# A change to a kernel

A Trainium2 kernel in raw Bass. Each change is traced through the code before it is run; then its result is given, and at the end why.

## The inputs

From the reference program:

~~~python
kernel_name = 'mk_dlrm_tower_d1_rec_r8_ea4f64'
~~~

The reference program's inputs, by name, type and shape:

~~~text
dense_ctx: float32 [1024, 16]
ids: int32 [1024, 32]
tbl_0: float32 [1000, 16]
tbl_1: float32 [12500, 16]
tbl_2: float32 [125000, 16]
tbl_3: float32 [12500, 16]
tbl_4: float32 [125000, 16]
tbl_5: float32 [1250, 16]
tbl_6: float32 [1000, 16]
tbl_7: float32 [1000, 16]
tbl_8: float32 [1250, 16]
tbl_9: float32 [125000, 16]
tbl_10: float32 [1000, 16]
tbl_11: float32 [12500, 16]
tbl_12: float32 [125000, 16]
tbl_13: float32 [125000, 16]
tbl_14: float32 [1000, 16]
tbl_15: float32 [1250, 16]
tbl_16: float32 [125000, 16]
tbl_17: float32 [12500, 16]
tbl_18: float32 [125000, 16]
tbl_19: float32 [12500, 16]
tbl_20: float32 [1000, 16]
tbl_21: float32 [12500, 16]
tbl_22: float32 [125000, 16]
tbl_23: float32 [125000, 16]
tbl_24: float32 [125000, 16]
tbl_25: float32 [1000, 16]
tbl_26: float32 [125000, 16]
tbl_27: float32 [1000, 16]
tbl_28: float32 [1250, 16]
tbl_29: float32 [1000, 16]
tbl_30: float32 [125000, 16]
tbl_31: float32 [12500, 16]
W_top1: float32 [208, 512]
b_top1: float32 [512]
W_top2: float32 [512, 256]
b_top2: float32 [256]
W_top3: float32 [256, 1]
L0_rec_W0: float32 [32, 32, 64]
L0_rec_W1: float32 [32, 64, 64]
L0_rec_W2: float32 [32, 64, 64]
~~~

## The kernel

This version passes the check below.

~~~python
from contextlib import ExitStack
import concourse.bass as bass
from concourse import mybir
F32 = mybir.dt.float32
I32 = mybir.dt.int32
U32 = mybir.dt.uint32
ALU = mybir.AluOpType
RELU = mybir.ActivationFunctionType.Relu
SQUARE = mybir.ActivationFunctionType.Square
AX_X = mybir.AxisListType.X
B, M, D = 1024, 32, 16
K = 64
Q = 4
CHUNK = 512
PAIR = 2 * CHUNK
NP = B * D // PAIR
BP = PAIR // D
BC = CHUNK // D
GPP = BP // Q
T = M // Q
ST = 4
XT = 2
QB = 2
RING = 4
POOL_RING = 2
M_BUFS = 3
POOL_FROM = 2
F1, F2 = 512, 256
NCTX = 16
SLOTS = [(1, 0)]
for _p in range(1, NP):
    SLOTS += [(1, _p), (2, _p - 1)]
SLOTS += [(2, NP - 1)]
NS = len(SLOTS)
SLOT_OF = {s: i for i, s in enumerate(SLOTS)}
def v0_units(i):
    return 3 if i >= POOL_FROM else 4
UNIT_BASE = [0]
for _i in range(NS):
    UNIT_BASE.append(UNIT_BASE[-1] + v0_units(_i) + 4)
POOL_SEQ = [("x", 2)]
for _i in range(POOL_FROM, NS):
    POOL_SEQ.append(("u", _i))
    if SLOTS[_i][0] == 1 and SLOTS[_i][1] + 1 < NP:
        POOL_SEQ.append(("x", SLOTS[_i][1] + 1))
POOL_AT = {s: i for i, s in enumerate(POOL_SEQ)}
def build(nc, ids, limits, tables, wa, wb, wd, sel, selt, w1, w2, wt1, bt1, wt2, bt2, wt3, dense, out):
    ctx = ExitStack()
    with ctx:
        def sb(name, shape, dt=F32):
            return ctx.enter_context(nc.sbuf_tensor(name, shape, dt))
        def pb(name, shape):
            return ctx.enter_context(nc.psum_tensor(name, shape, F32))
        def sem(name):
            return ctx.enter_context(nc.semaphore(name))
        x0_dram = nc.dram_tensor("x0_scratch", [NP, 2 * M, PAIR], F32).ap()
        ids_sb = sb("ids_sb", [128, NP * GPP], I32)
        lim_sb = sb("lim_sb", [128, 2])
        rows_sb = sb("rows_sb", [128, NP * GPP], U32)
        gath = [sb(f"gath{i}", [128, GPP, D]) for i in range(2)]
        x0c = [sb(f"x0c{i}", [2 * M, CHUNK]) for i in range(2)]
        x_rep = sb("x_rep", [128, PAIR])
        x_rot = sb("x_rot", [128, XT, PAIR])
        xsq = sb("xsq", [2 * M, CHUNK])
        sums_sq = sb("sums_sq", [128, QB, PAIR])
        m_rep = sb("m_rep", [128, M_BUFS * T, PAIR])
        wa_sb = sb("wa_sb", [128, ST, K])
        wb_sb = sb("wb_sb", [128, ST, K])
        w0_sb = sb("w0_sb", [128, ST, K])
        wd_sb = sb("wd_sb", [2 * M, K])
        wdiag_sb = sb("wdiag_sb", [2 * M, K])
        sel_sb = sb("sel_sb", [2 * M, QB, 128])
        selt_sb = sb("selt_sb", [128, QB, 2 * M])
        w_sb = [None, sb("w1_sb", [128, 2, T, K]), sb("w2_sb", [128, 2, T, K])]
        b1_sb = sb("b1_sb", [128, F1 // 128])
        b2_sb = sb("b2_sb", [128, F2 // 128])
        wt3_sb = sb("wt3_sb", [128, F2 // 128])
        state = [sb(f"state{l}", [128, CHUNK]) for l in range(3)]
        z_sb = [sb(f"z{l}_sb", [128, NP, BC]) for l in range(3)]
        xb = [sb(f"xb{i}", [128, PAIR]) for i in range(2)]
        prod = sb("prod", [128, RING, 2, PAIR])
        prod_pool = sb("prod_pool", [128, POOL_RING, 2, PAIR])
        spare = (NP - 3) % M_BUFS * T
        z01 = m_rep[:, spare, :]
        z2c = m_rep[0:K + NCTX, spare + 1, :]
        wt2_sb = m_rep[:, spare + 2, :].rearrange("p (c f) -> p c f", f=F2)
        wt1a = m_rep[:, spare + 3, 0:F1]
        wt1b = m_rep[0:K + NCTX, spare + 3, F1:2 * F1]
        h1 = prod[:, 0:2, :, :].rearrange("p a b c -> p (a b) c")
        h2 = prod[:, 2, :, :]
        y_sb = prod[0:1, 3, 0, :]
        rep = [pb(f"rep{v}", [128, PAIR]) for v in range(2)]
        acc1 = pb("acc1", [128, CHUNK])
        acc2 = pb("acc2", [128, CHUNK])
        pair_sum = pb("pair_sum", [128, PAIR])
        acc0 = pair_sum[:, 0:CHUNK]
        acc_of = [acc0, acc1, acc2]
        top = [rep[0][:, 0:CHUNK], rep[0][:, CHUNK:PAIR], rep[1][:, 0:CHUNK], rep[1][:, CHUNK:PAIR]]
        ids_in = sem("ids_in")
        w0_in = sem("w0_in")
        w1_in = sem("w1_in")
        w2_in = sem("w2_in")
        top_in = sem("top_in")
        rows_ready = sem("rows_ready")
        w0_summed = sem("w0_summed")
        w0_ready = sem("w0_ready")
        diag_summed = sem("diag_summed")
        diag_ready = sem("diag_ready")
        gathered = [sem(f"gathered{i}") for i in range(2)]
        x0_stored = sem("x0_stored")
        x0c_in = [sem(f"x0c_in{i}") for i in range(2)]
        x_in = sem("x_in")
        m_in = [[sem(f"m_in{i}_{j}") for j in range(T // 2)] for i in range(M_BUFS)]
        sums_ready = sem("sums_ready")
        sq_ready = sem("sq_ready")
        sq_used = sem("sq_used")
        xsq_ready = sem("xsq_ready")
        first_x = sem("first_x")
        first_rep = sem("first_rep")
        l0_done = sem("l0_done")
        rep0_ready = sem("rep0_ready")
        rep1_ready = sem("rep1_ready")
        xb_ready = sem("xb_ready")
        unit_ready = sem("unit_ready")
        unit_used = sem("unit_used")
        pool_ready = sem("pool_ready")
        pool_used = sem("pool_used")
        state_ready = [sem(f"state_ready{l}") for l in range(3)]
        z_ready = [sem(f"z_ready{l}") for l in range(3)]
        z_in = [sem(f"z_in{i}") for i in range(2)]
        top_ready = sem("top_ready")
        top_read = sem("top_read")
        y_ready = sem("y_ready")
        out_done = sem("out_done")
        def after(eng, s, count):
            if count > 0:
                eng.wait_ge(s, count)
        def m_tiles(p, t, n):
            first = p % M_BUFS * T + t
            return m_rep[:, first:first + n, :]
        def m_loaded(eng, p, j):
            eng.wait_ge(m_in[p % M_BUFS][j], 16 * Q * (p // M_BUFS + 1))
        def x_multiplied(eng, p):
            if p < 2:
                eng.wait_ge(first_x, p + 1)
            else:
                eng.wait_ge(pool_ready, POOL_AT[("x", p)] + 1)
        def slot_read(eng, i):
            eng.wait_ge(unit_ready, UNIT_BASE[i + 1])
            if i >= POOL_FROM:
                eng.wait_ge(pool_ready, POOL_AT[("u", i)] + 1)
        block = ctx.enter_context(nc.Block())
        @block.sync
        def _(sp):
            sp.dma_start(ids_sb[:, :], ids).then_inc(ids_in, 16)
            sp.dma_start(lim_sb[:, :], limits).then_inc(ids_in, 16)
            for p in range(NP):
                sp.wait_ge(gathered[p % 2], 16 * GPP * (p // 2 + 1))
                dst = x0_dram[p].rearrange("(again m) c -> again (m c)", again=2).rearrange("again (r c) -> r again c", c=PAIR // Q)
                src = gath[p % 2][:, :, :].rearrange("r g d -> r (g d)")
                sp.dma_start(dst, src[:, None, :].to_broadcast([128, 2, PAIR // Q])).then_inc(x0_stored, 16)
                sp.wait_ge(x0_stored, 16 * (p + 1))
                after(sp, l0_done, p - 1)
                for a in range(2):
                    sp.dma_start(x0c[p % 2][M * a:M * a + M, :],
                                 x0_dram[p, 0:M, CHUNK * a:CHUNK * a + CHUNK]).then_inc(x0c_in[p % 2], 16)
                if p > 0:
                    x_multiplied(sp, p - 1)
                rows = x0_dram[p, 0:1, :]
                src = bass.AP(rows.tensor, rows.offset, [[PAIR, M], [0, Q], [1, PAIR]])
                sp.dma_start(x_rep[:, :], src).then_inc(x_in, 16)
                for t in range(XT):
                    rows = x0_dram[p, 1 + Q * t:2 + Q * t, :]
                    src = bass.AP(rows.tensor, rows.offset, [[PAIR, M], [PAIR, Q], [1, PAIR]])
                    sp.dma_start(x_rot[:, t, :], src).then_inc(x_in, 16)
                if p >= M_BUFS:
                    slot_read(sp, SLOT_OF[(2, p - M_BUFS)])
                for j in range(T // 2):
                    for q in range(Q):
                        m = T * q + 2 * j
                        rows = x0_dram[p, m:m + 1, :]
                        src = bass.AP(rows.tensor, rows.offset, [[0, M], [1, 2 * PAIR]])
                        dst = m_tiles(p, 2 * j, 2)[M * q:M * q + M]
                        sp.dma_start(dst, src).then_inc(m_in[p % M_BUFS][j], 16)
            slot_read(sp, SLOT_OF[(2, NP - 3)])
            for src, dst in ((wt1[0:2 * K, :], wt1a), (wt1[2 * K:3 * K + NCTX, :], wt1b), (wt2, wt2_sb), (wt3, wt3_sb[:, :]),
                             (bt1, b1_sb[:, :]), (bt2, b2_sb[:, :]), (dense, z2c[K:K + NCTX, :])):
                sp.dma_start(dst, src).then_inc(top_in, 16)
            for half in range(2):
                ps = slice(NP // 2 * half, NP // 2 * half + NP // 2)
                for l, dst in ((0, z01[0:K, :]), (1, z01[K:2 * K, :]), (2, z2c[0:K, :])):
                    sp.wait_ge(z_ready[l], ps.stop)
                    v = dst.rearrange("k (p a b) -> k p a b", a=2, b=BC)
                    for a in range(2):
                        sp.dma_start(v[:, ps, a, :], z_sb[l][K * a:K * a + K, ps, :]).then_inc(z_in[half], 16)
            sp.wait_ge(y_ready, Q)
            sp.dma_start(out.rearrange("b one -> one b"), y_sb).then_inc(out_done, 16)
            sp.wait_ge(out_done, 16)
        @block.gpsimd
        def _(pool):
            def gather(p, first, count):
                after(pool, x0_stored, 16 * (p - 1))
                for g in range(first, first + count):
                    pool.indirect_dma_start(
                        out=gath[p % 2][:, g, :], out_offset=None, in_=tables,
                        in_offset=bass.IndirectOffsetOnAxis(ap=rows_sb[:, p * GPP + g:p * GPP + g + 1], axis=0),
                    ).then_inc(gathered[p % 2], 16)
            def product(at, in0, in1):
                if at < POOL_RING:
                    pool.wait_ge(l0_done, at + 1)
                else:
                    pool.wait_ge(pool_used, at - POOL_RING + 1)
                nc.gpsimd.tensor_tensor(prod_pool[:, at % POOL_RING], in0, in1[:, None, :].to_broadcast([128, 2, PAIR]),
                                        ALU.mult).then_inc(pool_ready, 1)
            def layer0_product(p):
                pool.wait_ge(x_in, 16 * (1 + XT) * (p + 1))
                product(POOL_AT[("x", p)], x_rot[:, :, :], x_rep)
            def unit(i):
                l, p = SLOTS[i]
                m_loaded(pool, p, T // 2 - 1)
                pool.wait_ge(xb_ready, i - POOL_FROM + 1)
                product(POOL_AT[("u", i)], m_tiles(p, T - 2, 2), xb[i % 2])
            pool.wait_ge(rows_ready, 1)
            for p in range(3):
                gather(p, 0, GPP)
            gather(3, 0, GPP // 2)
            layer0_product(2)
            gather(3, GPP // 2, GPP // 2)
            for i in range(POOL_FROM, NS):
                l, p = SLOTS[i]
                if l == 1:
                    unit(i)
                    if p + 2 < NP:
                        gather(p + 2, 0, 4)
                    if p + 1 < NP:
                        layer0_product(p + 1)
                    if p + 2 < NP:
                        gather(p + 2, 4, 2)
                else:
                    more = 3 < p + 3 < NP
                    if more:
                        gather(p + 3, 6, 5)
                    unit(i)
                    if more:
                        gather(p + 3, 11, 5)
        @block.vector
        def _(dve):
            dve.wait_ge(ids_in, 32)
            nc.vector.tensor_scalar(rows_sb[:, :], ids_sb[:, :], lim_sb[:, 0:1], lim_sb[:, 1:2],
                                    ALU.min, ALU.add).then_inc(rows_ready, 1)
            dve.wait_ge(w0_in, 5 * 16)
            nc.vector.tensor_tensor(w0_sb[:, 0:XT, :], wa_sb[:, 0:XT, :], wb_sb[:, 0:XT, :], ALU.add)
            nc.vector.tensor_tensor(wa_sb[:, XT:ST, :], wa_sb[:, XT:ST, :], wb_sb[:, XT:ST, :], ALU.add).then_inc(w0_summed, 1)
            dve.wait_ge(w0_summed, 1)
            nc.vector.tensor_scalar(w0_sb[:, XT:ST, :], wa_sb[:, XT:ST, :], 0.5, None, ALU.mult).then_inc(w0_ready, 1)
            dve.wait_ge(diag_summed, 1)
            nc.vector.tensor_tensor(wdiag_sb[:, :], wd_sb[:, :], acc1[0:2 * M, 0:K], ALU.subtract).then_inc(diag_ready, 1)
            def first_layer0(p):
                dve.wait_ge(x_in, 16 * (1 + XT) * (p + 1))
                nc.vector.tensor_tensor(prod_pool[:, p], x_rot[:, :, :], x_rep[:, None, :].to_broadcast([128, XT, PAIR]),
                                        ALU.mult).then_inc(first_x, 1)
            def unit(number, in0, in1):
                after(dve, unit_used, number - RING + 1)
                nc.vector.tensor_tensor(prod[:, number % RING], in0, in1[:, None, :].to_broadcast([128, 2, PAIR]),
                                        ALU.mult).then_inc(unit_ready, 1)
            def sum_d(l, p):
                dve.wait_ge(state_ready[l], p + 1)
                nc.vector.tensor_reduce(out=z_sb[l][:, p, :], in_=state[l][:, :].rearrange("k (b d) -> k b d", d=D),
                                        op=ALU.add, axis=AX_X).then_inc(z_ready[l], 1)
            first_layer0(0)
            dve.wait_ge(state_ready[0], 1)
            for v in range(2):
                for q in range(Q):
                    last = nc.vector.tensor_copy(rep[v][M * q:M * q + M, CHUNK:PAIR], state[0][K + M * v:K + M * v + M, :])
                last.then_inc(first_rep, 1)
            for i, (l, p) in enumerate(SLOTS):
                base, nv = UNIT_BASE[i], v0_units(i)
                if i >= POOL_FROM:
                    dve.wait_ge(xb_ready, i - POOL_FROM + 1)
                else:
                    dve.wait_ge(rep0_ready, i + 1)
                if i == 0:
                    dve.wait_ge(first_rep, 1)
                for u in range(nv):
                    m_loaded(dve, p, u)
                    unit(base + u, m_tiles(p, 2 * u, 2), rep[0])
                    if u == 1 and l == 1:
                        sum_d(0, p)
                dve.wait_ge(rep1_ready, i + 1)
                if i == 0:
                    dve.wait_ge(first_rep, 2)
                for u in range(T // 2):
                    m_loaded(dve, p, u)
                    unit(base + nv + u, m_tiles(p, 2 * u, 2), rep[1])
                    if i == 0 and u == 0:
                        first_layer0(1)
                    if u == 0 and l == 1 and p > 0:
                        sum_d(1, p - 1)
                    if u == 0 and i == NS - 1:
                        sum_d(1, NP - 1)
                    if u == 1 and l == 1 and p > 1:
                        sum_d(2, p - 2)
                    if u == 1 and i == NS - 1:
                        sum_d(2, NP - 2)
            sum_d(2, NP - 1)
            dve.wait_ge(top_ready, 2 * (F1 + F2) // 128 + 1)
            for j in range(2, Q):
                nc.vector.tensor_copy(y_sb[:, B // Q * j:B // Q * j + B // Q],
                                      top[0][M * j:M * j + 1, 0:B // Q]).then_inc(y_ready, 1)
        @block.scalar
        def _(act):
            for src, dst, signal in ((wa, wa_sb[:, :, :], w0_in), (wb, wb_sb[:, :, :], w0_in), (wd, wd_sb[:, :], w0_in),
                                     (selt, selt_sb[:, :, :], w0_in), (sel, sel_sb[:, :, :], w0_in),
                                     (w1, w_sb[1][:, :, :, :], w1_in), (w2, w_sb[2][:, :, :, :], w2_in)):
                act.dma_start(dst, src).then_inc(signal, 16)
            def relu_state(l, p):
                after(act, z_ready[l], p)
                if l < 2 and p > 0:
                    act.wait_ge(rep1_ready, SLOT_OF[(l + 1, p - 1)] + 1)
                nc.scalar.activation(state[l][:, :], acc_of[l][:, :], RELU).then_inc(state_ready[l], 1)
            def relu_slot(i):
                act.wait_ge(unit_used, UNIT_BASE[i + 1])
                if i >= POOL_FROM:
                    act.wait_ge(pool_used, POOL_AT[("u", i)] + 1)
                relu_state(*SLOTS[i])
            def relu0(p):
                act.wait_ge(l0_done, p + 1)
                relu_state(0, p)
            def squares(p):
                act.wait_ge(x0c_in[p % 2], 32 * (p // 2 + 1))
                after(act, l0_done, p)
                nc.scalar.activation(xsq[:, :], x0c[p % 2][:, :], SQUARE).then_inc(xsq_ready, 1)
                for t in range(QB):
                    act.wait_ge(sums_ready, QB * p + t + 1)
                    after(act, sq_used, p)
                    nc.scalar.activation(sums_sq[:, t, :], pair_sum[:, :], SQUARE).then_inc(sq_ready, 1)
            def replicate(i, v, chunks=2):
                l, p = SLOTS[i]
                act.wait_ge(state_ready[l - 1], p + 1)
                for a in range(chunks):
                    for q in range(Q):
                        last = nc.scalar.copy(rep[v][M * q:M * q + M, CHUNK * a:CHUNK * a + CHUNK],
                                              state[l - 1][K * a + M * v:K * a + M * v + M, :])
                last.then_inc(rep1_ready if v else rep0_ready, 1)
            squares(0)
            relu0(0)
            replicate(0, 0, 1)
            replicate(0, 1, 1)
            for i, (l, p) in enumerate(SLOTS):
                if i > 0:
                    act.wait_ge(unit_ready, UNIT_BASE[i])
                    replicate(i, 1)
                    relu_slot(i - 1)
                if l == 1 and p + 1 < NP:
                    squares(p + 1)
                if i == 0:
                    relu0(1)
                if l == 2 and p + 2 < NP:
                    relu0(p + 2)
                if i + 1 < NS:
                    act.wait_ge(unit_ready, UNIT_BASE[i] + v0_units(i))
                    replicate(i + 1, 0)
                    if i + 1 >= POOL_FROM:
                        act.wait_ge(rep0_ready, i + 2)
                        if i - 1 >= POOL_FROM:
                            act.wait_ge(pool_ready, POOL_AT[("u", i - 1)] + 1)
                        nc.scalar.copy(xb[(i + 1) % 2][:, :], rep[0][:, :]).then_inc(xb_ready, 1)
            relu_slot(NS - 1)
            act.wait_ge(top_in, 7 * 16)
            g = 0
            for half in range(2):
                for mt in range(F1 // 128):
                    act.wait_ge(top_ready, g + 1)
                    nc.scalar.activation(h1[:, mt, CHUNK * half:CHUNK * half + CHUNK], top[g % 4], RELU,
                                         bias=b1_sb[:, mt:mt + 1]).then_inc(top_read, 1)
                    g += 1
            for half in range(2):
                for mt in range(F2 // 128):
                    act.wait_ge(top_ready, g + 1)
                    nc.scalar.activation(h2[:, mt, CHUNK * half:CHUNK * half + CHUNK], top[g % 4], RELU,
                                         bias=b2_sb[:, mt:mt + 1]).then_inc(top_read, 1)
                    g += 1
            act.wait_ge(top_ready, g + 1)
            for j in range(2):
                nc.scalar.copy(y_sb[:, B // Q * j:B // Q * j + B // Q],
                               top[0][M * j:M * j + 1, 0:B // Q]).then_inc(y_ready, 1)
        @block.tensor
        def _(pe):
            def pair_sums(p, t):
                n = QB * p + t
                pe.wait_ge(x0c_in[p % 2], 32 * (p // 2 + 1))
                if t == 0:
                    after(pe, state_ready[0], p)
                else:
                    pe.wait_ge(sq_ready, n)
                for a in range(2):
                    last = nc.tensor.matmul(pair_sum[:, CHUNK * a:CHUNK * a + CHUNK], sel_sb[M * a:M * a + M, t, :],
                                            x0c[p % 2][M * a:M * a + M, :], start=True, stop=True)
                last.then_inc(sums_ready, 1)
            def layer0(p):
                pe.wait_ge(sq_ready, QB * p + QB)
                for t in range(QB):
                    for a in range(2):
                        last = nc.tensor.matmul(acc0[K * a:K * a + K, :], w0_sb[:, XT + t, :],
                                                sums_sq[:, t, CHUNK * a:CHUNK * a + CHUNK], start=t == 0, stop=False)
                last.then_inc(sq_used, 1)
                x_multiplied(pe, p)
                at = p if p < 2 else POOL_AT[("x", p)] % POOL_RING
                for t in range(XT):
                    for a in range(2):
                        last = nc.tensor.matmul(acc0[K * a:K * a + K, :], w0_sb[:, t, :],
                                                prod_pool[:, at, t, CHUNK * a:CHUNK * a + CHUNK], start=False, stop=False)
                if p >= 2:
                    last.then_inc(pool_used, 1)
                pe.wait_ge(xsq_ready, p + 1)
                for a in range(2):
                    last = nc.tensor.matmul(acc0[K * a:K * a + K, :], wdiag_sb[M * a:M * a + M, :],
                                            xsq[M * a:M * a + M, :], start=False, stop=True)
                last.then_inc(l0_done, 1)
            def unit(acc, src, ws, start, stop, used):
                for k, w in enumerate(ws):
                    for a in range(2):
                        last = nc.tensor.matmul(acc[K * a:K * a + K, :], w, src[:, k, CHUNK * a:CHUNK * a + CHUNK],
                                                start=start and k == 0, stop=stop and k == 1)
                last.then_inc(used, 1)
            pe.wait_ge(w0_ready, 1)
            for t in range(QB):
                last = nc.tensor.matmul(acc1[0:2 * M, 0:K], selt_sb[:, t, :], w0_sb[:, XT + t, :], start=t == 0, stop=t == QB - 1)
            last.then_inc(diag_summed, 1)
            pair_sums(0, 0)
            pair_sums(0, 1)
            pe.wait_ge(diag_ready, 1)
            layer0(0)
            pe.wait_ge(w1_in, 16)
            pe.wait_ge(w2_in, 16)
            for i, (l, p) in enumerate(SLOTS):
                base, nv = UNIT_BASE[i], v0_units(i)
                acc, w = acc_of[l], w_sb[l]
                pooled = i >= POOL_FROM
                after(pe, state_ready[l], p)
                for n in range(nv + 4):
                    pe.wait_ge(unit_ready, base + n + 1)
                    v, u = (0, n) if n < nv else (1, n - nv)
                    unit(acc, prod[:, (base + n) % RING], [w[:, v, 2 * u + k, :] for k in range(2)],
                         n == 0, not pooled and n == nv + 3, unit_used)
                    if l == 1 and p + 1 < NP:
                        if n == 3:
                            pair_sums(p + 1, 0)
                        if n == 5:
                            pair_sums(p + 1, 1)
                    if i == 0 and n == 6:
                        layer0(1)
                    if l == 2 and p + 2 < NP and n == 0:
                        layer0(p + 2)
                if pooled:
                    at = POOL_AT[("u", i)]
                    pe.wait_ge(pool_ready, at + 1)
                    unit(acc, prod_pool[:, at % POOL_RING], [w[:, 0, T - 2 + k, :] for k in range(2)], False, True, pool_used)
            pe.wait_ge(top_in, 7 * 16)
            g = 0
            for half in range(2):
                pe.wait_ge(z_in[half], 6 * 16)
                cols = slice(CHUNK * half, CHUNK * half + CHUNK)
                for mt in range(F1 // 128):
                    f = slice(128 * mt, 128 * mt + 128)
                    after(pe, top_read, g - 3)
                    nc.tensor.matmul(top[g % 4], wt1a[:, f], z01[:, cols], start=True, stop=False)
                    nc.tensor.matmul(top[g % 4], wt1b[:, f], z2c[:, cols], start=False, stop=True).then_inc(top_ready, 1)
                    g += 1
            for half in range(2):
                cols = slice(CHUNK * half, CHUNK * half + CHUNK)
                for mt in range(F2 // 128):
                    pe.wait_ge(top_read, max(g - 3, (half + 1) * (F1 // 128)))
                    for kt in range(F1 // 128):
                        last = nc.tensor.matmul(top[g % 4], wt2_sb[:, kt, 128 * mt:128 * mt + 128], h1[:, kt, cols],
                                                start=kt == 0, stop=kt == F1 // 128 - 1)
                    last.then_inc(top_ready, 1)
                    g += 1
            pe.wait_ge(top_read, g)
            for kt in range(F2 // 128):
                for j in range(Q):
                    last = nc.tensor.matmul(top[0][M * j:M * j + 1, 0:B // Q], wt3_sb[:, kt:kt + 1],
                                            h2[:, kt, B // Q * j:B // Q * j + B // Q],
                                            start=kt == 0, stop=kt == F2 // 128 - 1)
            last.then_inc(top_ready, 1)
def kernel(**inputs):
    import numpy as np
    import concourse.bacc as bacc
    from concourse.bass_utils import run_bass_kernel_spmd
    nc = bacc.Bacc("TRN2", target_bir_lowering=False, num_devices=1)
    tbls = [np.asarray(inputs[f"tbl_{f}"]) for f in range(M)]
    sizes = np.array([t.shape[0] for t in tbls])
    firsts = np.concatenate([[0], np.cumsum(sizes)[:-1]])
    w0 = np.asarray(inputs["L0_rec_W0"])
    k = np.arange(1, M // 2 + 1).reshape(ST, 1, Q) + np.zeros((1, M, 1), int)
    m = np.arange(M).reshape(1, M, 1) + np.zeros((ST, 1, Q), int)
    pm, ph = m.ravel(), (m + k).ravel() % M
    twice = (k.ravel() < M // 2).astype(np.float32)[:, None]
    def by_pair(a):
        return a.reshape(ST, 128, K).transpose(1, 0, 2)
    sel = np.zeros((M, ST * 128), np.float32)
    sel[pm, np.arange(ST * 128)] = 1
    sel[ph, np.arange(ST * 128)] = 1
    sel = sel.reshape(M, ST, 128)[:, XT:]
    def by_tile(w):
        return np.asarray(w).reshape(Q, T, 2, M, K).transpose(0, 3, 2, 1, 4).reshape(128, 2, T, K)
    def by_column(v, n):
        return np.asarray(v).reshape(n, 128).T
    ids = np.asarray(inputs["ids"]).reshape(NP, Q, GPP, M).transpose(3, 1, 0, 2).reshape(128, -1)
    args = {
        "ids": ids,
        "limits": np.repeat(np.stack([sizes - 1, firsts], 1).astype(np.float32), Q, axis=0),
        "tables": np.concatenate(tbls, axis=0),
        "wa": by_pair(w0[pm, ph]),
        "wb": by_pair(np.where(twice, w0[ph, pm], np.zeros_like(w0[ph, pm]))),
        "wd": np.tile(w0[np.arange(M), np.arange(M)], (2, 1)),
        "sel": np.tile(sel, (2, 1, 1)),
        "selt": np.tile(sel.transpose(2, 1, 0), (1, 1, 2)),
        "w1": by_tile(inputs["L0_rec_W1"]),
        "w2": by_tile(inputs["L0_rec_W2"]),
        "wt1": np.asarray(inputs["W_top1"]),
        "bt1": by_column(inputs["b_top1"], F1 // 128),
        "wt2": np.asarray(inputs["W_top2"]).reshape(F1 // 128, 128, F2).transpose(1, 0, 2),
        "bt2": by_column(inputs["b_top2"], F2 // 128),
        "wt3": by_column(inputs["W_top3"], F2 // 128),
        "dense": np.asarray(inputs["dense_ctx"]).T,
    }
    arrays, aps = {}, []
    for name, a in args.items():
        a = np.ascontiguousarray(a)
        arrays[f"in_{name}"] = a
        aps.append(nc.dram_tensor(f"in_{name}", a.shape, mybir.dt.from_np(a.dtype), kind="ExternalInput").ap())
    aps.append(nc.dram_tensor("out_y", (B, 1), F32, kind="ExternalOutput").ap())
    build(nc, *aps)
    r = run_bass_kernel_spmd(nc, [arrays], core_ids=[0])
    return r.results[0]["out_y"]
~~~

## The check

Each version is built for the chip and then run in the instruction-level simulator with its race detector on. The run must end, and the outputs must be finite and agree with the reference within bounds. A version can fail by a data race, a semaphore race, a deadlock, NaN or inf, wrong values, a read of memory that it has not written, or a refusal by the build. The simulator fills memory that was never written with NaN and refuses most reads of bytes that still belong to an earlier tile. The race detector takes semaphore waits and drains, with what follows from them, as order. Queue order serves between TensorE's matmuls and transposes, except in the row-tile case below; on another engine it does not order a compute instruction's write after an earlier compute instruction's read, whatever the distance. It also counts as data races, when nothing orders them, two engines on one PSUM bank and 32-partition quadrant, reads included; two matmuls from different row tiles of one tiling mode into one bank and quadrant; and two Pool instructions in which different Q7 cores both read or both write the same 16 partitions, the cores being counted from each operand's start partition. A wait on an engine's compute instruction covers its earlier compute instructions. Most reads of SBUF or PSUM bytes last written under another tensor's name are refused, padding included.

## Change 1, to the kernel above

~~~diff
--- before.py
+++ after.py
@@ -24,7 +24,7 @@
 RING = 4
 POOL_RING = 2
 M_BUFS = 3
-POOL_FROM = 2
+POOL_FROM = 3
 F1, F2 = 512, 256
 NCTX = 16
 SLOTS = [(1, 0)]
@@ -38,6 +38,7 @@
 UNIT_BASE = [0]
 for _i in range(NS):
     UNIT_BASE.append(UNIT_BASE[-1] + v0_units(_i) + 4)
+SUMS_AT = [(3, 5), (4, 6)] + [(0, 3)] * NS
 POOL_SEQ = [("x", 2)]
 for _i in range(POOL_FROM, NS):
     POOL_SEQ.append(("u", _i))
@@ -198,12 +199,14 @@
             sp.wait_ge(out_done, 16)
         @block.gpsimd
         def _(pool):
-            def gather(p, first, count):
-                after(pool, x0_stored, 16 * (p - 1))
-                for g in range(first, first + count):
+            def gather(first, count):
+                for n in range(first, min(first + count, NP * GPP)):
+                    p, g = n // GPP, n % GPP
+                    if g == 0:
+                        after(pool, x0_stored, 16 * (p - 1))
                     pool.indirect_dma_start(
                         out=gath[p % 2][:, g, :], out_offset=None, in_=tables,
-                        in_offset=bass.IndirectOffsetOnAxis(ap=rows_sb[:, p * GPP + g:p * GPP + g + 1], axis=0),
+                        in_offset=bass.IndirectOffsetOnAxis(ap=rows_sb[:, n:n + 1], axis=0),
                     ).then_inc(gathered[p % 2], 16)
             def product(at, in0, in1):
                 if at < POOL_RING:
@@ -221,28 +224,24 @@
                 pool.wait_ge(xb_ready, i - POOL_FROM + 1)
                 product(POOL_AT[("u", i)], m_tiles(p, T - 2, 2), xb[i % 2])
             pool.wait_ge(rows_ready, 1)
-            for p in range(3):
-                gather(p, 0, GPP)
-            gather(3, 0, GPP // 2)
+            gather(0, 56)
             layer0_product(2)
-            gather(3, GPP // 2, GPP // 2)
+            gather(56, 16)
+            ahead = 72
             for i in range(POOL_FROM, NS):
                 l, p = SLOTS[i]
                 if l == 1:
                     unit(i)
-                    if p + 2 < NP:
-                        gather(p + 2, 0, 4)
+                    gather(ahead, 4)
                     if p + 1 < NP:
                         layer0_product(p + 1)
-                    if p + 2 < NP:
-                        gather(p + 2, 4, 2)
+                    gather(ahead + 4, 2)
+                    ahead += 6
                 else:
-                    more = 3 < p + 3 < NP
-                    if more:
-                        gather(p + 3, 6, 5)
+                    gather(ahead, 5)
                     unit(i)
-                    if more:
-                        gather(p + 3, 11, 5)
+                    gather(ahead + 5, 5)
+                    ahead += 10
         @block.vector
         def _(dve):
             dve.wait_ge(ids_in, 32)
@@ -284,8 +283,10 @@
                 for u in range(nv):
                     m_loaded(dve, p, u)
                     unit(base + u, m_tiles(p, 2 * u, 2), rep[0])
-                    if u == 1 and l == 1:
+                    if u == 1 and l == 1 and p < 2:
                         sum_d(0, p)
+                    if u == 1 and l == 1 and p > 0:
+                        sum_d(1, p - 1)
                 dve.wait_ge(rep1_ready, i + 1)
                 if i == 0:
                     dve.wait_ge(first_rep, 2)
@@ -294,14 +295,12 @@
                     unit(base + nv + u, m_tiles(p, 2 * u, 2), rep[1])
                     if i == 0 and u == 0:
                         first_layer0(1)
-                    if u == 0 and l == 1 and p > 0:
-                        sum_d(1, p - 1)
-                    if u == 0 and i == NS - 1:
+                    if u == 0 and l == 2 and p + 2 < NP:
+                        sum_d(0, p + 2)
+                    if u == 1 and l == 2 and p > 0:
+                        sum_d(2, p - 1)
+                    if u == 1 and i == NS - 1:
                         sum_d(1, NP - 1)
-                    if u == 1 and l == 1 and p > 1:
-                        sum_d(2, p - 2)
-                    if u == 1 and i == NS - 1:
-                        sum_d(2, NP - 2)
             sum_d(2, NP - 1)
             dve.wait_ge(top_ready, 2 * (F1 + F2) // 128 + 1)
             for j in range(2, Q):
@@ -326,14 +325,14 @@
             def relu0(p):
                 act.wait_ge(l0_done, p + 1)
                 relu_state(0, p)
-            def squares(p):
+            def square_x(p):
                 act.wait_ge(x0c_in[p % 2], 32 * (p // 2 + 1))
                 after(act, l0_done, p)
                 nc.scalar.activation(xsq[:, :], x0c[p % 2][:, :], SQUARE).then_inc(xsq_ready, 1)
-                for t in range(QB):
-                    act.wait_ge(sums_ready, QB * p + t + 1)
-                    after(act, sq_used, p)
-                    nc.scalar.activation(sums_sq[:, t, :], pair_sum[:, :], SQUARE).then_inc(sq_ready, 1)
+            def square(p, t):
+                act.wait_ge(sums_ready, QB * p + t + 1)
+                after(act, sq_used, p)
+                nc.scalar.activation(sums_sq[:, t, :], pair_sum[:, :], SQUARE).then_inc(sq_ready, 1)
             def replicate(i, v, chunks=2):
                 l, p = SLOTS[i]
                 act.wait_ge(state_ready[l - 1], p + 1)
@@ -342,29 +341,49 @@
                         last = nc.scalar.copy(rep[v][M * q:M * q + M, CHUNK * a:CHUNK * a + CHUNK],
                                               state[l - 1][K * a + M * v:K * a + M * v + M, :])
                 last.then_inc(rep1_ready if v else rep0_ready, 1)
-            squares(0)
+            def copy_xb(i):
+                if i < POOL_FROM:
+                    return
+                act.wait_ge(rep0_ready, i + 1)
+                if i - 2 >= POOL_FROM:
+                    act.wait_ge(pool_ready, POOL_AT[("u", i - 2)] + 1)
+                nc.scalar.copy(xb[i % 2][:, :], rep[0][:, :]).then_inc(xb_ready, 1)
+            square_x(0)
+            square(0, 0)
+            square(0, 1)
             relu0(0)
             replicate(0, 0, 1)
             replicate(0, 1, 1)
             for i, (l, p) in enumerate(SLOTS):
+                nxt = p + 1 if l == 1 and p + 1 < NP else None
                 if i > 0:
                     act.wait_ge(unit_ready, UNIT_BASE[i])
                     replicate(i, 1)
-                    relu_slot(i - 1)
-                if l == 1 and p + 1 < NP:
-                    squares(p + 1)
                 if i == 0:
+                    square_x(1)
+                    square(1, 0)
+                    square(1, 1)
                     relu0(1)
+                elif i > 1 and nxt is not None:
+                    square_x(nxt)
+                    square(nxt, 0)
                 if l == 2 and p + 2 < NP:
                     relu0(p + 2)
+                at_once = 0 < i < NS - 1 and SLOTS[i + 1] == (2, SLOTS[i - 1][1])
+                if at_once:
+                    relu_slot(i - 1)
                 if i + 1 < NS:
                     act.wait_ge(unit_ready, UNIT_BASE[i] + v0_units(i))
                     replicate(i + 1, 0)
-                    if i + 1 >= POOL_FROM:
-                        act.wait_ge(rep0_ready, i + 2)
-                        if i - 1 >= POOL_FROM:
-                            act.wait_ge(pool_ready, POOL_AT[("u", i - 1)] + 1)
-                        nc.scalar.copy(xb[(i + 1) % 2][:, :], rep[0][:, :]).then_inc(xb_ready, 1)
+                    copy_xb(i + 1)
+                if i == 1:
+                    square_x(nxt)
+                    square(nxt, 0)
+                    square(nxt, 1)
+                elif i > 1 and nxt is not None:
+                    square(nxt, 1)
+                if i > 0 and not at_once:
+                    relu_slot(i - 1)
             relu_slot(NS - 1)
             act.wait_ge(top_in, 7 * 16)
             g = 0
@@ -443,19 +462,16 @@
                     v, u = (0, n) if n < nv else (1, n - nv)
                     unit(acc, prod[:, (base + n) % RING], [w[:, v, 2 * u + k, :] for k in range(2)],
                          n == 0, not pooled and n == nv + 3, unit_used)
-                    if l == 1 and p + 1 < NP:
-                        if n == 3:
-                            pair_sums(p + 1, 0)
-                        if n == 5:
-                            pair_sums(p + 1, 1)
+                    if l == 1 and p + 1 < NP and n in SUMS_AT[i]:
+                        pair_sums(p + 1, SUMS_AT[i].index(n))
                     if i == 0 and n == 6:
                         layer0(1)
-                    if l == 2 and p + 2 < NP and n == 0:
-                        layer0(p + 2)
                 if pooled:
                     at = POOL_AT[("u", i)]
                     pe.wait_ge(pool_ready, at + 1)
                     unit(acc, prod_pool[:, at % POOL_RING], [w[:, 0, T - 2 + k, :] for k in range(2)], False, True, pool_used)
+                if i > 0 and l == 1 and p + 1 < NP:
+                    layer0(p + 1)
             pe.wait_ge(top_in, 7 * 16)
             g = 0
             for half in range(2):
~~~

### Trace

1. The diff in order.
   - `POOL_FROM` goes from 2 to 3. This changes `v0_units(2)`, `UNIT_BASE`, `POOL_SEQ` and `POOL_AT`.
   - `SUMS_AT` is new and gives the PE positions of `pair_sums`.
   - `gather` takes a flat range n, with the `x0_stored` wait only at g == 0. The Pool schedule is rewritten with `ahead`.
   - The DVE `sum_d` calls move.
   - ACT: `squares` splits into `square_x` and `square`, `copy_xb` is a function, and `relu_slot(i-1)` moves later unless `at_once`.
   - PE: `pair_sums` positions change, and `layer0(p+1)` moves to the end of slot (1,p).

2. Constants: NP=16, GPP=16, T=8, NS=32. SLOTS are 0:(1,0), 1:(1,1), 2:(2,0), 3:(1,2), 4:(2,1), up to 29:(1,15), 30:(2,14), 31:(2,15). So (1,p) is slot 2p-1 and (2,p) is slot 2p+2, with (1,0) at 0 and (2,15) at 31. UNIT_BASE is 0, 8, 16, 24, 31, and so on. Slot 2 has four v0 units, and PE stops it at n == 7 since `pooled` is false. Its `w` index u=3 is therefore covered by DVE.

3. Does the Pool sequence match the order of `pool_used`? POOL_SEQ is x2, u3, x3, u4, u5, x4, u6. PE does layer0(2) at the end of slot 1, u3 then layer0(3) in slot 3, u4 in slot 4, and u5 then layer0(4) in slot 5. The orders agree. At 0 (x2) waits `l0_done` 1 and at 1 (u3) waits `l0_done` 2, which cover the reads of DVE's first products in `prod_pool[0]` and `prod_pool[1]`. x3 (at 2) waits `pool_used` 1, the read of x2.

4. Gathers. `gather(0, 56)` covers batches 0 to 2 and half of 3, then 56..71, then 72..77 at i=3 and 78..87 at i=4. Each slot pair adds 16, without a hole, and `min(..., 256)` ends it. Is `gath` overwritten under the store now that the wait sits only at g == 0? n=64 waits `x0_stored` 48, the completed store of batch 2. Later n are behind that wait on the same issuing sequencer. Batch 4's increments to `gathered[0]` begin only after SP has passed batch 2's wait of 512, so counts never mix. The indirect offset column n equals the old p*GPP+g.

5. Can Pool block itself? At slot (1,p) `ahead` is 40+16p, so batch p+1 was finished at Pool slot 2p-2 (for p = 2 before the loop, by `gather(56, 16)`), before `layer0_product(p+1)` needs it. The crossing into batch p+3 at slot 2p waits for the store of p+1, already implied by the `x_in` wait of `layer0_product(p+1)`. For the first trip, x2 needs SP iteration 2, which needs `first_x` 2 and `l0_done` 1, none behind a later Pool step. SP's wait for a free m buffer at p is slot 2p-4, already behind the slots concerned; at p=3 it is slot 2, which uses DVE alone.

6. ACT and state contents. `at_once` is true at i=1 (SLOTS[2]=(2,0), SLOTS[0]=(1,0)) and at i=30 (SLOTS[31]=(2,15), SLOTS[29]=(1,15)). In both, `replicate(i+1, 0)` needs the state of slot i-1, and the relu comes first. At odd i=2p-1 ≥ 3, `replicate(2p, 0)` needs state[1] of p-1, slot i-2, made at the end of iteration i-1. state[1] of p is written at the end of iteration 2p, after `replicate(2p, 1)`; its `rep1_ready` wait is 2p+1, already reached. At i=30 the wait is 31, reached by `replicate(30, 1)`.

7. First trips for deadlock.
   - Iteration 0: square(1,0) and square(1,1) meet PE's n=3 and n=5, and relu0(1) meets layer0(1) at n=6. DVE provides `first_x` 2 after unit 4.
   - Iteration 1: replicate(1,1), relu_slot(0) on `unit_used` 8, then `unit_ready` 12, replicate(2,0), and the squares of 2. PE's pair_sums(2,0) follows n=4; pair_sums(2,1) follows n=6 and waits `sq_ready` 5. DVE's sum_d(1,0) in slot 1 needs relu_slot(0), which precedes ACT's wait for 12. This cycle is open.
   - Iteration 2: relu0(2) needs `l0_done` 3, from the end of PE slot 1, whose squares were issued in iteration 1. After `unit_ready` 20, replicate(3,0) and copy_xb(3), relu_slot(1) needs `unit_used` 16 and `z_ready[1]` 1, both already due.

8. A middle trip, slot (1,p)=2p-1. PE n=0 waits `state_ready[1]` p, made at the end of ACT iteration 2p-2, and pair_sums(p+1,0) waits `state_ready[0]` p+1, made by relu0(p) in that same iteration. ACT square(nxt,0) then needs only n=0. square(nxt,1) comes after copy_xb(2p), which waits for Pool u(2p-2); that product waits for the use of u(2p-3), an earlier PE slot. layer0(p+1) gets both squares from iteration 2p-1. DVE's sum_d(0,p+1) stands in slot 2p and relu0(p+1) in ACT iteration 2p, after replicate(2p,1). No wait points forward.

9. The last trips. sum_d(0,·) runs 0, 1, then 2..15 in slots 2..28. sum_d(1,·) runs 0..14 in slots 1..29, and 15 in slot 31. sum_d(2,·) runs 0..14 in slots 4..31, then 15. At slot 31, sum_d(2,14) waits `state_ready[2]` 15 from relu_slot(30), at the end of iteration 31, which needs PE slot 30 and `z_ready[2]` 14 from sum_d(2,13) in slot 30. PE slot 31 waits for the same relu. sum_d(1,15) has relu_slot(29) from iteration 30. The counts in `z_ready` stay in order.

10. PSUM banks. `pair_sum` shares its first bank with `acc0`. Does pair_sums overwrite it before the relu? `after(pe, state_ready[0], p)` closes that, and layer0 waits `sq_ready` 2p+2 before its start=True. The row tiles of pair_sums write different banks (CHUNK is 512 fp32, one bank), and the later t follows an ACT read. The Trainium skill's PSUM page calls concurrent access by two engines to one bank and quadrant a collision, reads included. copy_xb reads rep[0] while DVE may read rep[1], other banks; DVE's slot i starts on `xb_ready` for i ≥ 3 and on `rep0_ready` for slots 0..2, where no xb copy exists.

11. Same-engine hazards on ACT. `replicate(i+1, 0)` overwrites rep[0] after copy_xb(i) read it: DVE waited `xb_ready` before the units whose `unit_ready` ACT then awaits, so it is ordered. xb[i%2] rewriting waits for u(i-2); slots 3 and 4 are first writes. sums_sq is guarded by `sq_used` and xsq by `l0_done`.

12. The tail. `slot_read(2,13)` still precedes the loads into m buffer 1. PE reaches `top` only after all `unit_ready` and u31, and u31 waited for the last xb copy, so rep is free. h1 is written after `unit_used` is complete.

13. No suspicion leads to a failure. The riskiest change is the delayed `relu_slot(i - 1)` with its overwrite of `state[1]`; it is closed by `act.wait_ge(rep1_ready, SLOT_OF[(l + 1, p - 1)] + 1)` and by the `at_once` cases at 1 and 30. The forecast is that the version passes.

Verdict before the run: it passes the check (chance of passing: 93 in 100).

### Result

The version passed the check. It also gave the right result on a Trainium2 chip.

## Why change 1 passed

A near version deadlocked:

~~~text
DeadlockException: Deadlock detected!
simulate(): machine quiescent with 6 timeline(s) still parked — deadlock:
  Core 0: DVE waits for ACT, ACT waits for DVE.
  Core 0: DVE is stuck at I-1525 (TensorReduce, kernel.py:267): state_ready1 (Sem143) is 0 and must be >= 1. ACT I-2411 (Activation, kernel.py:319) would add 1, but comes 15 instructions after I-2392, where ACT is stuck; 15 more instructions would add to it.
  Core 0: ACT is stuck at I-2392 (EventSemaphore, just before kernel.py:341): unit_ready (Sem138) is 10 and must be >= 12. DVE I-1528 (TensorTensor, kernel.py:263) would add 1, but comes 2 instructions after I-1525, where DVE is stuck; 216 more instructions would add to it.
[cut]
~~~

From that version to this one:

~~~diff
--- before.py
+++ after.py
@@ -370,4 +370,7 @@
                 if l == 2 and p + 2 < NP:
                     relu0(p + 2)
+                at_once = 0 < i < NS - 1 and SLOTS[i + 1] == (2, SLOTS[i - 1][1])
+                if at_once:
+                    relu_slot(i - 1)
                 if i + 1 < NS:
                     act.wait_ge(unit_ready, UNIT_BASE[i] + v0_units(i))
@@ -380,5 +383,5 @@
                 elif i > 1 and nxt is not None:
                     square(nxt, 1)
-                if i > 0:
+                if i > 0 and not at_once:
                     relu_slot(i - 1)
             relu_slot(NS - 1)
~~~

The delayed `relu_slot(i - 1)` is the weak place. At i=1 the next slot is (2,0), whose `replicate(2, 0)` waits for `state_ready[1]` 1, and only `relu_slot(0)` provides it. DVE needs it as well: in slot 1, after u == 1, `sum_d(1, 0)` waits for the same count.

The near version ran `relu_slot(0)` only at the end of ACT iteration 1, after `act.wait_ge(unit_ready, UNIT_BASE[i] + v0_units(i))`, which is 8 + 4 = 12. Slot 0 gives 8 units and slot 1 gives two before the reduction, so `unit_ready` stops at 10. The message says exactly this: ACT at I-2392 has 10 and needs 12, while DVE at I-1525 needs `state_ready1` from ACT I-2411, which comes after I-2392.

`if at_once: relu_slot(i - 1)` puts the activation before that wait. Its only wait there is `unit_used` 8, which PE reaches at the end of slot 0 with squares that ACT issued in iteration 0, so it can run. The test also holds at i=30, where `replicate(31, 0)` needs the state from slot 29; that case without the line was not run. At the other i from 1 on, the state that the next replicate reads was made earlier.

The rule comes from the code and the message: a signal must not stand behind a wait that depends on it.

The trace in hindsight. Steps 6 and 7 decided it: step 6 finds `at_once` true at i=1 and i=30, and step 7 sets `relu_slot(0)` before ACT's wait for 12. The near run confirms the i=1 cycle. Recounted: UNIT_BASE 0, 8, 16, 24, 31; gathers 72..77 and 78..87; `relu_slot(29)` waiting `rep1_ready` 31; the reductions of steps 8 and 9. The pass settles the simulator's view of the Pool order, the later squares and the reordered reductions; the chip result was right too.

To carry over. When a signalling instruction is moved later on its engine, list every wait it now stands behind and check whether the engine that must satisfy each one first needs that signal. Check the first and last slots apart, where the alternation of layers breaks.
